# A change to a kernel

A Trainium2 kernel in raw Bass. Each change is traced through the code before it is run; then its result is given, and at the end why.

## The inputs

From the reference program:

~~~python
kernel_name = 'mk_decoder_postln_d1_seqx_r8_d112e0'
~~~

The reference program's inputs, by name, type and shape:

~~~text
x: float32 [4, 256, 128]
ctx_1024: float32 [4, 256, 128]
mask_BxSxS2_if1: int32 [4, 256, 256]
L0_attn_Wq: float32 [128, 128]
L0_attn_Wk: float32 [128, 128]
L0_attn_Wv: float32 [128, 128]
L0_attn_Wo: float32 [128, 128]
L0_attn_b_o: float32 [128]
L0_attn_rel_k_emb: float32 [65, 8]
L0_attn_rel_v_emb: float32 [65, 8]
L0_xattn_Wq: float32 [128, 128]
L0_xattn_bq: float32 [128]
L0_xattn_Wk: float32 [128, 128]
L0_xattn_bk: float32 [128]
L0_xattn_Wv: float32 [128, 128]
L0_xattn_bv: float32 [128]
L0_xattn_Wo: float32 [128, 128]
L0_xattn_bo: float32 [128]
L0_ffn_w1_w: float32 [512, 128]
L0_ffn_w1_s: float32 [512]
L0_ffn_w2_w: float32 [512, 128]
L0_ffn_w2_s: float32 [512]
L0_ffn_h1_w: float32 [512, 512]
L0_ffn_h1_s: float32 [512]
L0_ffn_h2_w: float32 [512, 512]
L0_ffn_h2_s: float32 [512]
L0_ffn_w3_w: float32 [128, 512]
L0_ffn_w3_s: float32 [128]
~~~

## The kernel

This version passes the check below. Parts that the changes do not touch are left out, as marked.

~~~python
from contextlib import ExitStack
import concourse.bass as bass
from concourse import mybir
F32 = mybir.dt.float32
BF16 = mybir.dt.bfloat16
I32 = mybir.dt.int32
ALU = mybir.AluOpType
ACT = mybir.ActivationFunctionType
AX = mybir.AxisListType
P = 128
B, S, D = 4, 256, 128
H, DK = 16, 8
G, K4 = 4, 4
PAIRS = H // 2
STACK = [(0, 0), (0, 1), (0, 2), (1, 0), (1, 1), (2, 0)]
SHIFT = len(STACK) * DK
WIDE = 128
TOK = B * S
NT = TOK // P
HID = 512
NO = HID // P
MAX_REL = 32
NREL = 2 * MAX_REL + 1
BLK = 64
WIN = [0, 32, 96, 128]
VWIN = WIN + [(w + P) % S for w in WIN]
EPS = 1e-5
NEG = -1.0e9
HALO = 384
BH = B * H
VC = DK + 1
HI, MID, LO = range(P, P + 3)
LAST, FIRST = P + 3, P + 4
WQ, WK, WV, WO = range(4)
ROW_BO, ROW_XBV, ROW_XBO, ROW_S3 = range(4)
COL_XBQ, COL_XBK, COL_S1, COL_S2, COL_H1, COL_H2 = 0, 1, 2, 2 + NO, 2 + 2 * NO, 2 + 3 * NO
def build(nc, x, xT, ctxT, mask, consts, ones, w_self, relk, relv, relv_far, w_cross, vectors, columns,
          w1, w2, h1, h2, w3, out):
    with ExitStack() as ctx:
        def sb(name, shape, dt=F32, stack=ctx):
            return stack.enter_context(nc.sbuf_tensor(name, shape, dt))
        def sem(name):
            return ctx.enter_context(nc.semaphore(name))
        ps = ctx.enter_context(nc.psum_tensor("ps", [P, 8, 512], F32))
        con = sb("con", [P, P + 8])
        ident = con[:, 0:P]
        w_sb = sb("w_sb", [P, 4, D])
        xw_sb = sb("xw_sb", [P, 4, D])
        rows = sb("rows", [P, 4, D])
        cols = sb("cols", [P, 2 + 4 * NO])
        kT = sb("kT", [P, TOK])
        v_nat = sb("v_nat", [P, NT, D])
        near = sb("near", [P, S, BH])
        rv = sb("rv", [P, P * DK + WIDE - 2 * DK])
        pvs = sb("pvs", [P, 2, BH, VC])
        half_pow = sb("half_pow", [P, NT])
        mv = sb("mv", [P, 3, NT, 2])
        rstd = sb("rstd", [P, 3, NT])
        stats = sb("stats", [P, NT, 6])
        early = ExitStack()
        table = sb("table", [P, 2 * P], BF16, stack=early)
        rvfar = sb("rvfar", [P, 4, DK], stack=early)
        q_st = sb("q_st", [P, PAIRS, 2, B, S], BF16, stack=early)
        k_st = sb("k_st", [P, 2, PAIRS, 2, 2 * S], BF16, stack=early)
        V_RUN = 2 * B * 2 * H * 2 * VC
# ... lines 66 to 73 left out
        mt = sb("mt", [3 * H, B, S], BF16, stack=early)
        with ExitStack() as projecting:
            relraw = sb("relraw", [P, 2 * P], stack=projecting)
            cut_bf = sb("cut_bf", [P, 2, 2 * P], BF16, stack=projecting)
            q_part = sb("q_part", [P, 2, 3, 512], BF16, stack=projecting)
            k_part = sb("k_part", [P, 2, 2, 3, 512], BF16, stack=projecting)
        far = sb("far", [P, 2, 512], stack=early)
        early.close()
        x_nat = sb("x_nat", [P, NT, D])
        mask_sb = sb("mask_sb", [P, NT, S], I32)
        w1_sb = sb("w1_sb", [P, HID])
        w2_sb = sb("w2_sb", [P, HID])
        h1_sb = sb("h1_sb", [P, NO, HID])
        h2_sb = sb("h2_sb", [P, NO, HID])
        w3_sb = sb("w3_sb", [P, NO, D])
        rvo = sb("rvo", [BH, S, DK])
        lsum = sb("lsum", [P, 2, BH])
        num = sb("num", [P, 2, BH, DK])
        catt = sb("catt", [P, 2, BH, DK])
        cattT = sb("cattT", [P, TOK])
        y = sb("y", [P, NT, D])
        xb = sb("xb", [P, 2, NT, D])
        xn = sb("xn", [P, 3, NT, D])
        xnT = sb("xnT", [P, 2, TOK])
        qT = sb("qT", [P, TOK])
        keep = sb("keep", [P, NT, S])
        pen = sb("pen", [P, NT, S])
        sc = sb("sc", [P, NT, S])
        smax = sb("smax", [P, NT])
        ssum = sb("ssum", [P, NT])
        srec = sb("srec", [P, NT])
        silu = sb("silu", [P, 2, 512])
        flat = near[:, :, :].rearrange("p i m -> p (i m)")
        left = flat[:, 0:2 * 512].rearrange("p (n t) -> p n t", n=2)
        at = 2 * 512
        cut = flat[:, at:at + 5 * 2 * P].rearrange("p (n u) -> p n u", n=5)
        at += 5 * 2 * P
        xT_sb = flat[:, at:at + B * HALO].rearrange("p (b j) -> p b j", b=B)
        ctx_sb = flat[:, at + B * HALO:at + B * HALO + TOK]
        hid = flat[:, 0:2 * NO * TOK].rearrange("p (l f o t) -> p l f o t", l=2, f=2, o=NO)
        at = 2 * NO * TOK
        pT = flat[:, at:at + 2 * TOK].rearrange("p (t j i) -> p t j i", t=NT, j=2)
        cT = flat[:, at + 2 * TOK:at + 3 * TOK]
        q_way = nc.dram_tensor("q_way", [2, len(STACK), D, 512], BF16, kind="Internal").ap()
        k_way = nc.dram_tensor("k_way", [2, 2, 3, D, 512], BF16, kind="Internal").ap()
        m_way = nc.dram_tensor("m_way", [B, 3, 2, PAIRS, S], BF16, kind="Internal").ap()
        ld_x = [sem(f"ld_x{n}") for n in range(2)]
        ld_table, ld_cross, ld_relv = sem("ld_table"), sem("ld_cross"), sem("ld_relv")
        ld_tail, ld_weights = sem("ld_tail"), sem("ld_weights")
# ... lines 123 to 148 left out
        xn_done, xnT_ready, xnT_copied = sem("xn_done"), sem("xnT_ready"), sem("xnT_copied")
        qT_ready, qT_copied = sem("qT_ready"), sem("qT_copied")
        xs_ready, xs_max, xs_exp = sem("xs_ready"), sem("xs_max"), sem("xs_exp")
        pT_ready, pT_copied = sem("pT_ready"), sem("pT_copied")
        cT_ready, cT_copied = sem("cT_ready"), sem("cT_copied")
        gate_ready, silu_done, gate_done = sem("gate_ready"), sem("silu_done"), sem("gate_done")
        mid1_ready, mid1_done = sem("mid1_ready"), sem("mid1_done")
        mid2_ready, mid2_done = sem("mid2_ready"), sem("mid2_done")
        ffn_ready, stored = sem("ffn_ready"), sem("stored")
        N_TABLE, N_CROSS, N_RELV, N_TAIL, N_WEIGHTS = 2, 4, 2, 4, 5
        N_Q_WAYS, N_Q_STACK = 3, 2
        N_K_WAYS, N_K_STACK = 1, 6
        CUTS = [("q", 0, 0), ("k", 1, 0), ("q", 0, 1), ("k", 1, 1), ("k", 0, 0), ("k", 0, 1)]
        Q_CUT = [CUTS.index(("q", 0, half)) for half in range(2)]
        K_CUT = [[CUTS.index(("k", side, half)) for half in range(2)] for side in range(2)]
        def heads_of(near, b, half, g):
            return near[:, half * P:(half + 1) * P, :].rearrange("p i (h b) -> p b h i", b=B)[
                :, b, K4 * g:K4 * g + K4, :]
        def units():
            for q in range(B * 2 * G):
                yield q, q // 8, q // G % 2, q % G
        Q_ZERO = 6
        REL_AFTER = [0] + [2] * 6 + [4] + [3] * 5 + [1, 0, 0]
        assert sum(REL_AFTER) == S // 8
        BANKS = ((4, 5, 0, 1), (6, 7, 2, 3))
        block = ctx.enter_context(nc.Block())
        @block.sync
        def _(sp):
            sp.dma_start(w_sb[:], w_self).then_inc(ld_x[0], 16)
            for n in range(2):
                sp.dma_start(xT_sb[:, 2 * n:2 * n + 2, :], xT[:, 2 * n:2 * n + 2, :]).then_inc(ld_x[n], 16)
            for dst, src in ((con, consts), (relraw, relk)):
                sp.dma_start(dst[:], src).then_inc(ld_table, 16)
            for dst, src in ((ctx_sb, ctxT), (xw_sb[:], w_cross), (cols[:], columns),
                             (rows[:], vectors.partition_broadcast(P))):
                sp.dma_start(dst, src).then_inc(ld_cross, 16)
            for side in range(2):
                r = side * BLK + SHIFT
                sp.dma_start(k_st[r:(side + 1) * BLK].rearrange("p f a b j -> p (f a b j)"),
                             ones.partition_broadcast(BLK - SHIFT)).then_inc(ones_placed, 16)
            sp.dma_start(rvfar[:], relv_far).then_inc(ld_relv, 16)
            slide = bass.AP(relv.tensor, 0, [[DK, P], [1, P * DK + WIDE - 2 * DK]])
            sp.dma_start(rv[:], slide).then_inc(ld_relv, 16)
            def write_parts(c):
                what, side, half = CUTS[c]
                sp.wait_ge(parts_done, c + 1)
                if what == "k":
                    sp.dma_start(k_way[side, half].rearrange("m c t -> c m t"),
                                 k_part[:, side, half]).then_inc(parts_out[c], 16)
                    return
                for part in range(3):
                    p0, n = [p for p, _ in STACK].index(part), 3 - part
                    sp.dma_start(q_way[half, p0:p0 + n].rearrange("p c t -> c p t"),
                                 q_part[:, half, part:part + 1, :].to_broadcast([P, n, 512])
                                 ).then_inc(parts_out[c], 16)
            def stack_parts(c):
                what, side, half = CUTS[c]
                sp.wait_ge(parts_out[c], 16 * (N_K_WAYS if what == "k" else N_Q_WAYS))
                if c == 0:
                    sp.wait_ge(zeros_set, 1)
                    sp.wait_ge(zeros_set_pool, 1)
                for e in range(2):
                    if what == "q":
# ... lines 212 to 233 left out
            for b in range(B):
                sp.wait_ge(negm_copied, b + 1)
                sp.dma_start(m_way[b].rearrange("m e a i -> (m e a) i"), mt[:, b, :]).then_inc(shift_out[b], 16)
                sp.wait_ge(shift_out[b], 16)
                if b == 0:
                    sp.wait_ge(rel_ready, S // 8)
                for e in range(2):
                    r = e * BLK + SHIFT
                    sp.dma_start(q_st[r:r + 3, :, e, b, :], m_way[b, :, e]).then_inc(shift_placed[b], 16)
            sp.wait_ge(pv_done, 4 * 8)
            for f in range(2):
                sp.dma_start(x_nat[:, 4 * f:4 * f + 4, :],
                             x.rearrange("(b f p) d -> f p b d", f=2, p=P)[f]).then_inc(ld_tail, 16)
                sp.dma_start(mask_sb[:, 4 * f:4 * f + 4, :],
                             mask.rearrange("(b f p) j -> f p b j", f=2, p=P)[f]).then_inc(ld_tail, 16)
            for dst, src in ((w1_sb[:], w1), (w2_sb[:], w2),
                             (h1_sb[:], h1.rearrange("(k p) o -> p k o", p=P)),
                             (h2_sb[:], h2.rearrange("(k p) o -> p k o", p=P)),
                             (w3_sb[:], w3.rearrange("(k p) o -> p k o", p=P))):
                sp.dma_start(dst, src).then_inc(ld_weights, 16)
            for f in range(2):
                sp.wait_ge(xn_done, 2 * NT + 4 * f + 4)
                sp.dma_start(out.rearrange("(b f p) d -> f p b d", f=2, p=P)[f],
                             xn[:, 2, 4 * f:4 * f + 4, :]).then_inc(stored, 16)
            sp.wait_ge(stored, 16 * 2)
        @block.tensor
        def _(pe):
            mm, turn = nc.tensor.matmul, nc.tensor.transpose
            for n in range(4):
                if n % 2 == 0:
                    pe.wait_ge(ld_x[n // 2], 16 * (2 - n // 2))
                mm(ps[:, n, :], w_sb[:, (WQ, WK)[n % 2], :], xT_sb[:, n // 2 * 2:n // 2 * 2 + 2, 0:S],
                   start=True, stop=True).then_inc(proj_ready, 1)
            pe.wait_ge(ld_cross, 16 * N_CROSS)
            for n in range(2):
                mm(ps[:, 6 + n, :], xw_sb[:, WK, :], ctx_sb[:, n * 512:(n + 1) * 512],
                   start=True, stop=True).then_inc(kT_ready, 1)
            for n in range(2 * B):
                b, side = n // 2, n % 2
# ... lines 273 to 321 left out
            def turn_maxima(b):
                pe.wait_ge(negm_done, b + 1)
                for half in range(2):
                    last = turn(ps[0:3 * H, 2, half * P:(half + 1) * P], negm_st[:, half, b, :], ident)
                last.then_inc(negm_turned, 1)
# ... lines 327 to 348 left out
            def vw_run(b, side, half, h):
                at = (((b * 2 + side) * 2 + half) * H + h) * 2 * VC
                return vw[:, at:at + WIDE]
# ... lines 352 to 391 left out
            values(*before)
            def relative_values(job):
                if job >= 4:
                    pe.wait_ge(relv_even, job - 3)
                    pe.wait_ge(relv_odd, job - 3)
                for e in range(16):
                    n = 16 * job + e
                    o = 2 * n - WIN[2 * n // BLK]
                    r0 = (P - 2 - o) * DK
                    last = mm(ps[:, job % 4, e * 2 * DK:e * 2 * DK + WIDE],
                              near[:, 2 * n:2 * n + 2, :].rearrange("p i m -> p (i m)"),
                              rv[:, r0:r0 + WIDE], start=True, stop=True)
                last.then_inc(relv_ready, 1)
            def turn_relative_values(f):
                pe.wait_ge(relv_even, 4 * f + 4)
                pe.wait_ge(relv_odd, 4 * f + 4)
                for d in range(DK):
                    last = turn(ps[:, BANKS[f][0], d * BH:(d + 1) * BH], rvo[:, f * P:(f + 1) * P, d],
                                con[0:BH, 0:BH])
                last.then_inc(relv_turned, 1)
            def turn_heads(f):
                pe.wait_ge(catt_done, f + 1)
                for b in range(B):
                    last = turn(ps[:, BANKS[f][1], b * P:(b + 1) * P],
                                catt[:, f, b * H:(b + 1) * H, :].rearrange("p h d -> p (h d)"), ident)
                last.then_inc(cattT_ready, 1)
            def attention_out(f):
                pe.wait_ge(cattT_copied, f + 1)
                for b in range(B):
                    t = 4 * f + b
                    last = mm(ps[:, BANKS[f][0], b * D:(b + 1) * D], cattT[:, t * P:(t + 1) * P], w_sb[:, WO, :],
                              start=True, stop=True)
                last.then_inc(att_ready, 1)
            def turn_x(layer, f):
                for b in range(B):
                    t = 4 * f + b
                    pe.wait_ge(xn_done, NT * layer + t + 1)
                    last = turn(ps[:, BANKS[f][1 + layer], b * P:(b + 1) * P], xn[:, layer, t, :], ident)
                last.then_inc(xnT_ready, 1)
            def cross_q(f):
                pe.wait_ge(xnT_copied, f + 1)
                mm(ps[:, BANKS[f][0], :], xw_sb[:, WQ, :], xnT[:, 0, f * 512:(f + 1) * 512],
                   start=True, stop=True).then_inc(qT_ready, 1)
            def cross_scores(f):
                pe.wait_ge(relv_even, 4 * f + 4 + 2 * (1 - f))
                pe.wait_ge(relv_odd, 4 * f + 4 + 2 * (1 - f))
                pe.wait_ge(qT_copied, f + 1)
                for b in range(B):
                    t = 4 * f + b
                    last = mm(ps[:, BANKS[f][2 + b // 2], b % 2 * S:(b % 2 + 1) * S], qT[:, t * P:(t + 1) * P],
                              kT[:, b * S:(b + 1) * S], start=True, stop=True)
                    if b % 2:
                        last.then_inc(xs_ready, 1)
            def turn_probabilities(f):
                for b in range(B):
                    t = 4 * f + b
                    pe.wait_ge(xs_exp, t + 1)
                    for jh in range(2):
                        last = turn(ps[:, BANKS[f][b // 2], (b % 2 * 2 + jh) * P:(b % 2 * 2 + jh + 1) * P],
                                    sc[:, t, jh * P:(jh + 1) * P], ident)
                    if b % 2:
                        last.then_inc(pT_ready, 1)
            def cross_values(f):
                pe.wait_ge(xv_biased, 2)
                for b in range(B):
                    pe.wait_ge(pT_copied, 2 * f + b // 2 + 1)
                    for jh in range(2):
                        last = mm(ps[:, BANKS[f][2], b * P:(b + 1) * P], v_nat[:, 2 * b + jh, :],
                                  pT[:, 4 * f + b, jh, :], start=(jh == 0), stop=(jh == 1))
                last.then_inc(cT_ready, 1)
            def cross_out(f):
                pe.wait_ge(cT_copied, f + 1)
                for b in range(B):
                    t = 4 * f + b
                    last = mm(ps[:, BANKS[f][3], b * D:(b + 1) * D], cT[:, t * P:(t + 1) * P], xw_sb[:, WO, :],
                              start=True, stop=True)
                last.then_inc(xatt_ready, 1)
            def gate(f, o):
                if f == 0 and o == 0:
                    pe.wait_ge(ld_weights, 16 * N_WEIGHTS)
                if o == 0:
                    pe.wait_ge(xnT_copied, 3 + f)
                if o >= 2:
                    pe.wait_ge(gate_done, 4 * f + o - 1)
                for e, w in ((0, w1_sb), (1, w2_sb)):
                    last = mm(ps[:, BANKS[f][o % 2 * 2 + e], :], w[:, o * P:(o + 1) * P],
                              xnT[:, 1, f * 512:(f + 1) * 512], start=True, stop=True)
                last.then_inc(gate_ready, 1)
            def hidden(layer, f, o):
                w, given, ready = ((h1_sb, gate_done, mid1_ready), (h2_sb, mid1_done, mid2_ready))[layer]
                pe.wait_ge(given, NO * (f + 1))
                for k in range(NO):
                    last = mm(ps[:, BANKS[f][o], :], w[:, k, o * P:(o + 1) * P],
                              hid[:, layer, f, k, :], start=(k == 0), stop=(k == NO - 1))
                last.then_inc(ready, 1)
            def network_out(f):
                if f == 0:
                    pe.wait_ge(w3_scaled, 1)
                pe.wait_ge(mid2_done, NO * (f + 1))
                for b in range(B):
                    for k in range(NO):
                        last = mm(ps[:, BANKS[f][0], b * D:(b + 1) * D], hid[:, 0, f, k, b * P:(b + 1) * P],
                                  w3_sb[:, k, :], start=(k == 0), stop=(k == NO - 1))
                last.then_inc(ffn_ready, 1)
            for job in range(5):
                relative_values(job)
            turn_relative_values(0)
            relative_values(5)
# ... lines 500 to 539 left out
        def _(act):
            run = nc.scalar.activation
            act.wait_ge(ld_table, 16 * N_TABLE)
            for half in range(2):
                act.wait_ge(proj_ready, 2 * half + 1)
                run(q_part[:, half, 0, :], ps[:, 2 * half, :], ACT.Copy).then_inc(upper_done, 1)
                act.wait_ge(proj_ready, 2 * half + 2)
                for side, bias in ((1, con[:, FIRST:FIRST + 1]), (0, con[:, LAST:LAST + 1])):
                    run(k_part[:, side, half, 0, :], ps[:, 2 * half + 1, :], ACT.Identity,
                        bias=bias).then_inc(upper_done, 1)
            act.wait_ge(ld_cross, 16 * N_CROSS)
            for n in range(2):
                act.wait_ge(kT_ready, n + 1)
                run(kT[:, n * 512:(n + 1) * 512], ps[:, 6 + n, :], ACT.Identity,
                    bias=cols[:, COL_XBK:COL_XBK + 1]).then_inc(kT_copied, 1)
            act.wait_ge(ones_set, 1)
            for n in range(2 * B):
                b, side = n // 2, n % 2
                act.wait_ge(v_ready, n + 1)
                for half in range(2):
                    last = run(vw_at[:, b, side, half, :, :, 0:DK].rearrange("p h e d -> p e h d"),
# ... lines 561 to 563 left out
            for n in range(2):
                act.wait_ge(xv_ready, n + 1)
                run(v_nat[:, 4 * n:4 * n + 4, :].rearrange("p t d -> p (t d)"), ps[:, 4 + n, :],
                    ACT.Copy).then_inc(xv_copied, 1)
            def copy_maxima(b):
                act.wait_ge(negm_turned, b + 1)
                run(mt[:, b, :], ps[0:3 * H, 2, 0:S], ACT.Copy).then_inc(negm_copied, 1)
            for n in range(S // 8):
                if n == sum(REL_AFTER[:2 * G]):
                    copy_maxima(0)
                act.wait_ge(rel_ready, n + 1)
                run(near[:, 8 * n:8 * n + 8, :].rearrange("p i m -> p (i m)"), ps[:, 6 + n % 2, :],
                    ACT.Copy).then_inc(rel_copied, 1)
            for q, b, half, g in units():
                act.wait_ge(far_ready, q + 1)
                if q >= 2:
                    act.wait_ge(pv_done, q - 1)
                run(far[:, q % 2, :], ps[:, 5 + q % 2, :], ACT.Exp, scale=float(DK) ** -0.5).then_inc(exp_far, 1)
                if q % 8 == 0 and b + 1 < B:
                    copy_maxima(b + 1)
                act.wait_ge(near_added, q + 1)
                tile = heads_of(near, b, half, g)
                run(tile, tile, ACT.Exp, scale=float(DK) ** -0.5).then_inc(exp_near, 1)
            def odd_values(job):
                act.wait_ge(relv_ready, job + 1)
                run(rvo[:, 32 * job + 1:32 * (job + 1):2, :],
                    ps[BH:P, job % 4, 0:32 * DK].rearrange("p (i e d) -> p i e d", e=2, d=DK)[:, :, 0, :],
                    ACT.Copy).then_inc(relv_odd, 1)
            def copy_half(to, f, bank, ready, count, done, bias=None):
                act.wait_ge(ready, count)
                o, i = to[:, f * 512:(f + 1) * 512], ps[:, BANKS[f][bank], :]
                if bias is None:
                    run(o, i, ACT.Copy).then_inc(done, 1)
                else:
                    run(o, i, ACT.Identity, bias=bias).then_inc(done, 1)
            def copy_heads(f):
                copy_half(cattT, f, 1, cattT_ready, f + 1, cattT_copied)
            def copy_x(layer, f):
                copy_half(xnT[:, layer, :], f, 1 + layer, xnT_ready, 2 * layer + f + 1, xnT_copied)
            def copy_q(f):
                copy_half(qT, f, 0, qT_ready, f + 1, qT_copied, cols[:, COL_XBQ:COL_XBQ + 1])
            def cross_exp(f):
                for t in range(4 * f, 4 * f + 4):
                    act.wait_ge(xs_max, t // 2 + 1)
                    run(sc[:, t, :], sc[:, t, :], ACT.Exp, bias=smax[:, t:t + 1],
                        accum_out=ssum[:, t:t + 1]).then_inc(xs_exp, 1)
            def copy_probabilities(f):
                for n in range(2):
                    act.wait_ge(pT_ready, 2 * f + n + 1)
                    t = 4 * f + 2 * n
                    run(pT[:, t:t + 2, :, :].rearrange("p t j i -> p (t j i)"), ps[:, BANKS[f][n], :],
                        ACT.Copy).then_inc(pT_copied, 1)
            def copy_context(f):
                copy_half(cT, f, 2, cT_ready, f + 1, cT_copied)
            def silu_gate(f, o):
                n = NO * f + o
                act.wait_ge(gate_ready, n + 1)
                if n >= 2:
                    act.wait_ge(gate_done, n - 1)
                run(silu[:, n % 2, :], ps[:, BANKS[f][o % 2 * 2], :], ACT.Silu,
                    scale=cols[:, COL_S1 + o:COL_S1 + o + 1]).then_inc(silu_done, 1)
            def gelu(layer, f, o):
                ready, done, c = ((mid1_ready, mid1_done, COL_H1), (mid2_ready, mid2_done, COL_H2))[layer]
                act.wait_ge(ready, NO * f + o + 1)
                run(hid[:, 1 - layer, f, o, :], ps[:, BANKS[f][o], :], ACT.Gelu,
                    scale=cols[:, c + o:c + o + 1]).then_inc(done, 1)
            for job in range(5):
                odd_values(job)
            copy_heads(0)
            for job in range(5, 8):
                odd_values(job)
            copy_x(0, 0)
# ... lines 636 to 660 left out
        def _(pool):
            nc.gpsimd.memset(vw[:], 1.0).then_inc(ones_set, 1)
            nc.gpsimd.memset(q_st[:, Q_ZERO:].rearrange("p a e b i -> p (a e b i)").bitcast(F32), 0.0
                             ).then_inc(zeros_set_pool, 1)
            nc.gpsimd.memset(half_pow[:], -0.5).then_inc(pool_step, 1)
            pool.wait_ge(ld_relv, 16 * N_RELV)
            for b in range(B):
# ... lines 668 to 680 left out
            pool.wait_ge(pool_step, 1)
            def reciprocal_deviation(layer, f):
                n = 2 * layer + f
                pool.wait_ge(ln_var, n + 1)
                r = rstd[:, layer, 4 * f:4 * f + 4]
                nc.gpsimd.tensor_scalar(r, mv[:, layer, 4 * f:4 * f + 4, 1], EPS, None, ALU.add
                                        ).then_inc(pool_step, 1)
                pool.wait_ge(pool_step, 2 + n)
                nc.gpsimd.tensor_tensor(r, r, half_pow[:, 4 * f:4 * f + 4], ALU.pow).then_inc(ln_rstd, 1)
            pool.wait_ge(ld_cross, 16 * N_CROSS)
            pool.wait_ge(ld_tail, 16 * N_TAIL)
            nc.gpsimd.tensor_tensor(xb[:, 0], x_nat[:], rows[:, ROW_BO:ROW_BO + 1, :].to_broadcast([P, NT, D]),
                                    ALU.add).then_inc(xb_done, 1)
            for f in range(2):
                t = slice(4 * f, 4 * f + 4)
                nc.gpsimd.tensor_scalar(pen[:, t, :], mask_sb[:, t, :], 0.0, NEG, ALU.is_equal, ALU.mult
                                        ).then_inc(mask_used, 1)
                pool.wait_ge(mask_used, 2 * f + 1)
                nc.gpsimd.tensor_scalar(keep[:, t, :], pen[:, t, :], 0.0, None, ALU.is_equal
                                        ).then_inc(mask_used, 1)
            pool.wait_ge(ld_weights, 16 * N_WEIGHTS)
            nc.gpsimd.tensor_tensor(w3_sb[:], w3_sb[:], rows[:, ROW_S3:ROW_S3 + 1, :].to_broadcast([P, NO, D]),
                                    ALU.mult).then_inc(w3_scaled, 1)
            for f in range(2):
                reciprocal_deviation(0, f)
# ... lines 706 to 714 left out
        def _(dve):
            v = nc.vector
            steps = [0]
            def settle(ins):
                steps[0] += 1
                ins.then_inc(dve_step, 1)
                dve.wait_ge(dve_step, steps[0])
            def col(c):
                return con[:, c:c + 1]
            v.memset(q_st[:, 0:Q_ZERO].rearrange("p a e b i -> p (a e b i)").bitcast(F32), 0.0).then_inc(zeros_set, 1)
            def cut_parts(whole, rest, parts):
                settle(v.tensor_copy(parts[0], whole))
                settle(v.tensor_tensor(rest, whole, parts[0], ALU.subtract))
                settle(v.tensor_copy(parts[1], rest))
                return v.tensor_tensor(parts[2], rest, parts[1], ALU.subtract)
            def cut_projection(c):
                what, side, half = CUTS[c]
                if what == "q":
                    dve.wait_ge(upper_done, 3 * half + 1)
                    parts = [q_part[:, half, m, :] for m in range(3)]
                    settle(v.tensor_tensor(left[:, c % 2, :], ps[:, 2 * half, :], parts[0], ALU.subtract))
                else:
                    dve.wait_ge(upper_done, 3 * half + 3)
                    parts = [k_part[:, side, half, m, :] for m in range(3)]
                    settle(v.scalar_tensor_tensor(left[:, c % 2, :], ps[:, 2 * half + 1, :], col((LAST, FIRST)[side]),
                                                  parts[0], ALU.add, ALU.subtract))
                settle(v.tensor_copy(parts[1], left[:, c % 2, :]))
                v.tensor_tensor(parts[2], left[:, c % 2, :], parts[1], ALU.subtract).then_inc(parts_done, 1)
            def cut_table():
                settle(v.tensor_scalar(cut[:, 0, :], relraw[:], relraw[:, 0:1], None, ALU.subtract))
                settle(cut_parts(cut[:, 0, :], cut[:, 1, :], [cut_bf[:, 0, :], cut_bf[:, 1, :], cut[:, 2, :]]))
                settle(v.tensor_scalar(cut[:, 3, :], cut_bf[:, 0, :], col(HI), None, ALU.mult))
                settle(v.scalar_tensor_tensor(cut[:, 4, :], cut_bf[:, 1, :], col(MID), cut[:, 3, :], ALU.mult, ALU.add))
                v.scalar_tensor_tensor(table[:], cut[:, 2, :], col(LO), cut[:, 4, :],
                                       ALU.mult, ALU.add).then_inc(table_done, 1)
            dve.wait_ge(ld_table, 16 * N_TABLE)
            for c in range(len(CUTS)):
                cut_projection(c)
                if c == 2:
                    cut_table()
            def maxima(b, half, g):
                u = (2 * b + half) * G + g
                for pair in range(2):
                    n, h = 2 * u + pair, K4 * g + 2 * pair
                    dve.wait_ge(nat_ready, n + 1)
                    v.tensor_reduce(mq[:, half, b, h:h + 2], ps[:, n % 2, :].rearrange("p (h j) -> p h j", h=2),
                                    AX.X, ALU.max).then_inc(nat_read, 1)
                dve.wait_ge(dist_ready, u + 1)
                v.tensor_reduce(mr[:, half, b, K4 * g:K4 * g + K4],
                                ps[:, 2, 0:K4 * 66].rearrange("p (h r) -> p h r", h=K4),
                                AX.X, ALU.max).then_inc(dist_read, 1)
            def shift(b):
                dve.wait_ge(dist_read, 8 * (b + 1))
                settle(v.scalar_tensor_tensor(negm[:, :, b, :], mq[:, :, b, :], -1.0, mr[:, :, b, :],
                                              ALU.mult, ALU.subtract))
                st = [negm_st[:, :, b, m * H:(m + 1) * H].rearrange("p f (e a) -> p f a e", e=2) for m in range(3)]
                def by_pair(t):
                    return t.rearrange("p f (a e) -> p f a e", e=2)
# ... lines 773 to 777 left out
                settle(v.tensor_copy(st[2], by_pair(negm[:, :, b, :])))
                dve.nop().then_inc(negm_done, 1)
            def add_relative(q, b, half, g):
                dve.wait_ge(near_ready, q + 1)
                if q == 0:
                    dve.wait_ge(rel_copied, S // 8)
                tile = heads_of(near, b, half, g)
                v.tensor_tensor(tile, ps[:, 3 + q % 2, :].rearrange("p (k i) -> p k i", k=K4), tile,
                                ALU.add).then_inc(near_added, 1)
            def copy_values(q, b, half):
                dve.wait_ge(pv_done, q + 1)
                for e in range(2):
                    r = slice(e * BLK, (e + 1) * BLK)
                    last = v.tensor_copy(pvs[r, half, b * H:(b + 1) * H, :],
                                         ps[r, 7, 0:2 * VC * H].rearrange("p (h e d) -> p h e d", e=2, d=VC)[:, :, e, :])
                last.then_inc(pv_copied, 1)
# ... lines 794 to 806 left out
            copy_values(4 * 8 - 1, B - 1, 1)
            def even_values(job):
                dve.wait_ge(relv_ready, job + 1)
                v.tensor_copy(rvo[:, 32 * job:32 * (job + 1):2, :],
                              ps[0:BH, job % 4, 0:32 * DK].rearrange("p (i e d) -> p i e d", e=2, d=DK)[:, :, 1, :]
                              ).then_inc(relv_even, 1)
            def heads_out(f):
                dve.wait_ge(relv_turned, f + 1)
                for b in range(B):
                    turned = ps[:, BANKS[f][0], :].rearrange("p (d h b) -> p b h d", d=DK, b=B)[:, b]
                    last = v.tensor_tensor(num[:, f, b * H:(b + 1) * H, :], turned,
                                           pvs[:, f, b * H:(b + 1) * H, 0:DK], ALU.add)
                settle(last)
                v.tensor_tensor(catt[:, f], num[:, f], lsum[:, f, :].unsqueeze(2).to_broadcast([P, BH, DK]),
                                ALU.mult).then_inc(catt_done, 1)
            def norm(layer, f):
                ready, bank, base = ((att_ready, 0, xb[:, 0]), (xatt_ready, 3, xb[:, 1]),
                                     (ffn_ready, 0, xn[:, 1]))[layer]
                t0 = slice(4 * f, 4 * f + 4)
                if layer == 0:
                    dve.wait_ge(xb_done, 1)
                if layer == 1:
                    dve.wait_ge(xb_done, 2 + f)
                    dve.wait_ge(xs_exp, 4 * f + 4)
                    settle(v.reciprocal(srec[:, t0], ssum[:, t0]))
                dve.wait_ge(ready, f + 1)
                src = ps[:, BANKS[f][bank], :].rearrange("p (t d) -> p t d", t=4)
                if layer == 1:
                    for b in range(B):
                        t = 4 * f + b
                        last = v.scalar_tensor_tensor(y[:, t, :], src[:, b, :], srec[:, t:t + 1], base[:, t, :],
                                                      ALU.mult, ALU.add)
                else:
                    last = v.tensor_tensor(y[:, t0, :], src, base[:, t0, :], ALU.add)
                settle(last)
                for t in range(4 * f, 4 * f + 4):
                    last = v.bn_stats(stats[:, t, :], y[:, t, :])
                settle(last)
                for t in range(4 * f, 4 * f + 4):
                    last = v.bn_aggr(mv[:, layer, t, :], stats[:, t, :])
                last.then_inc(ln_var, 1)
                dve.wait_ge(ln_rstd, 2 * layer + f + 1)
                for t in range(4 * f, 4 * f + 4):
                    v.tensor_scalar(xn[:, layer, t, :], y[:, t, :], mv[:, layer, t, 0:1],
                                    rstd[:, layer, t:t + 1], ALU.subtract, ALU.mult).then_inc(xn_done, 1)
            def mask_scores(f):
                dve.wait_ge(mask_used, 2 * f + 2)
                for n in range(2):
                    dve.wait_ge(xs_ready, 2 * f + n + 1)
                    two = slice(4 * f + 2 * n, 4 * f + 2 * n + 2)
                    settle(v.scalar_tensor_tensor(
                        sc[:, two, :], ps[:, BANKS[f][2 + n], :].rearrange("p (t j) -> p t j", t=2),
                        float(D) ** -0.5, keep[:, two, :], ALU.mult, ALU.mult))
                    settle(v.tensor_tensor(sc[:, two, :], sc[:, two, :], pen[:, two, :], ALU.add))
                    v.tensor_reduce(smax[:, two], sc[:, two, :], AX.X, ALU.max, negate=True).then_inc(xs_max, 1)
            def gated(f, o):
                n = NO * f + o
                dve.wait_ge(silu_done, n + 1)
                v.scalar_tensor_tensor(hid[:, 0, f, o, :], ps[:, BANKS[f][o % 2 * 2 + 1], :],
                                       cols[:, COL_S2 + o:COL_S2 + o + 1], silu[:, n % 2, :],
                                       ALU.mult, ALU.mult).then_inc(gate_done, 1)
            dve.wait_ge(pv_copied, 2 * B)
            for job in range(5):
                even_values(job)
                if job == 0:
                    settle(v.reciprocal(lsum[:], pvs[:, :, :, DK]))
            heads_out(0)
            even_values(5)
            even_values(6)
            norm(0, 0)
            even_values(7)
            heads_out(1)
            mask_scores(0)
            norm(0, 1)
            norm(1, 0)
            mask_scores(1)
            for o in range(NO):
                gated(0, o)
            norm(1, 1)
            for o in range(NO):
                gated(1, o)
            norm(2, 0)
            norm(2, 1)
def kernel(**inputs):
    import ml_dtypes
    import numpy as np
    import concourse.bacc as bacc
    from concourse.bass_utils import run_bass_kernel_spmd
    a = {k.replace("L0_", ""): np.asarray(v) for k, v in inputs.items()}
    tokens = a["x"].reshape(TOK, D)
    around = [j % S for j in range(HALO)]
    clipped = [min(max(u - (P - 1), -MAX_REL), MAX_REL) + MAX_REL for u in range(2 * P + WIDE // DK)]
    far_rows = [[(0 if (w + P) + c >= S else NREL - 1) for w in WIN] for c in range(P)]
    consts = np.zeros((P, P + 8), np.float32)
    consts[:, :P] = np.eye(P, dtype=np.float32)
    consts[:, LAST] = np.repeat(a["attn_rel_k_emb"][-1], H)
    consts[:, FIRST] = np.repeat(a["attn_rel_k_emb"][0], H)
    for r in range(P):
        if r % BLK < SHIFT:
            consts[r, HI + STACK[r % BLK // DK][1]] = 1
    def columns(s):
        return s.reshape(-1, P).T
    def side_by_side(*weights):
        return np.stack([a[w].T for w in weights], 1)
    order = np.arange(D).reshape(PAIRS, 2, DK).transpose(2, 1, 0).reshape(-1)
    w_self = side_by_side("attn_Wq", "attn_Wk", "attn_Wv", "attn_Wo")
    w_self[:, :WV] = w_self[:, :WV, order]
    arrays = dict(
        x=tokens, xT=a["x"].transpose(2, 0, 1)[:, :, around],
        ctxT=a["ctx_1024"].reshape(TOK, D).T, mask=a["mask_BxSxS2_if1"].reshape(TOK, S),
        consts=consts, ones=np.ones(PAIRS * B * 2 * S, ml_dtypes.bfloat16),
        w_self=w_self,
        relk=np.tile(a["attn_rel_k_emb"][clipped[:2 * P]].T, (H, 1)),
        relv=a["attn_rel_v_emb"][clipped], relv_far=a["attn_rel_v_emb"][far_rows],
        w_cross=side_by_side("xattn_Wq", "xattn_Wk", "xattn_Wv", "xattn_Wo"),
        vectors=np.stack([a["attn_b_o"], a["xattn_bv"], a["xattn_bo"], a["ffn_w3_s"]]),
        columns=np.concatenate([columns(a[n]) for n in (
            "xattn_bq", "xattn_bk", "ffn_w1_s", "ffn_w2_s", "ffn_h1_s", "ffn_h2_s")], 1),
        w1=a["ffn_w1_w"].T, w2=a["ffn_w2_w"].T, h1=a["ffn_h1_w"].T, h2=a["ffn_h2_w"].T, w3=a["ffn_w3_w"].T)
    arrays = {k: np.ascontiguousarray(v) for k, v in arrays.items()}
    nc = bacc.Bacc("TRN2", target_bir_lowering=False, num_devices=1)
    ap = {k: nc.dram_tensor("in_" + k, v.shape, mybir.dt.from_np(v.dtype), kind="ExternalInput").ap()
          for k, v in arrays.items()}
    result = nc.dram_tensor("out", (TOK, D), F32, kind="ExternalOutput").ap()
    build(nc, *(ap.get(n) for n in (
        "x", "xT", "ctxT", "mask", "consts", "ones", "w_self", "relk", "relv", "relv_far",
        "w_cross", "vectors", "columns", "w1", "w2", "h1", "h2", "w3")), result)
    r = run_bass_kernel_spmd(nc, [{"in_" + k: v for k, v in arrays.items()}], core_ids=[0])
    return r.results[0]["out"].reshape(B, S, D)
~~~

## The check

Each version is built for the chip and then run in the instruction-level simulator with its race detector on. The run must end, and the outputs must be finite and agree with the reference within bounds. A version can fail by a data race, a semaphore race, a deadlock, NaN or inf, wrong values, a read of memory that it has not written, or a refusal by the build. The simulator fills memory that was never written with NaN and refuses most reads of bytes that still belong to an earlier tile. The race detector takes semaphore waits and drains, with what follows from them, as order. Queue order serves between TensorE's matmuls and transposes, except in the row-tile case below; on another engine it does not order a compute instruction's write after an earlier compute instruction's read, whatever the distance. It also counts as data races, when nothing orders them, two engines on one PSUM bank and 32-partition quadrant, reads included; two matmuls from different row tiles of one tiling mode into one bank and quadrant; and two Pool instructions in which different Q7 cores both read or both write the same 16 partitions, the cores being counted from each operand's start partition. A wait on an engine's compute instruction covers its earlier compute instructions. Most reads of SBUF or PSUM bytes last written under another tensor's name are refused, padding included.

## Change 1, to the kernel above

~~~diff
--- before.py
+++ after.py
@@ -3,6 +3,7 @@
 from concourse import mybir
 F32 = mybir.dt.float32
 BF16 = mybir.dt.bfloat16
+F32R = mybir.dt.float32r
 I32 = mybir.dt.int32
 ALU = mybir.AluOpType
 ACT = mybir.ActivationFunctionType
@@ -26,6 +27,7 @@
 VWIN = WIN + [(w + P) % S for w in WIN]
 EPS = 1e-5
 NEG = -1.0e9
+PASSES = [(0, 0), (0, 1), (1, 0)]
 HALO = 384
 BH = B * H
 VC = DK + 1
@@ -50,9 +52,9 @@
         cols = sb("cols", [P, 2 + 4 * NO])
         kT = sb("kT", [P, TOK])
         v_nat = sb("v_nat", [P, NT, D])
-        near = sb("near", [P, S, BH])
         rv = sb("rv", [P, P * DK + WIDE - 2 * DK])
         pvs = sb("pvs", [P, 2, BH, VC])
+        silu = sb("silu", [P, 2, 512])
         half_pow = sb("half_pow", [P, NT])
         mv = sb("mv", [P, 3, NT, 2])
         rstd = sb("rstd", [P, 3, NT])
@@ -77,32 +79,37 @@
             cut_bf = sb("cut_bf", [P, 2, 2 * P], BF16, stack=projecting)
             q_part = sb("q_part", [P, 2, 3, 512], BF16, stack=projecting)
             k_part = sb("k_part", [P, 2, 2, 3, 512], BF16, stack=projecting)
+            with ExitStack() as big:
+                near = sb("near", [P, S, BH], stack=big)
+            with ExitStack() as big:
+                hid = sb("hid", [P, 2, 2, 2, NO, 512], F32R, stack=big)
         far = sb("far", [P, 2, 512], stack=early)
         early.close()
-        x_nat = sb("x_nat", [P, NT, D])
+        xb = sb("xb", [P, 2, NT, D])
         mask_sb = sb("mask_sb", [P, NT, S], I32)
-        w1_sb = sb("w1_sb", [P, HID])
-        w2_sb = sb("w2_sb", [P, HID])
-        h1_sb = sb("h1_sb", [P, NO, HID])
-        h2_sb = sb("h2_sb", [P, NO, HID])
+        W_ALL = 2 * HID + 2 * NO * HID
+        with ExitStack() as whole:
+            w_whole = sb("w_whole", [P, W_ALL], stack=whole)
+        w_part = [sb("w_lower", [P, W_ALL], F32R)]
+        w_part.insert(0, sb("w_upper", [P, W_ALL], F32R))
+        W1, W2, H1, H2 = 0, HID, 2 * HID, 2 * HID + NO * HID
         w3_sb = sb("w3_sb", [P, NO, D])
-        rvo = sb("rvo", [BH, S, DK])
         lsum = sb("lsum", [P, 2, BH])
-        num = sb("num", [P, 2, BH, DK])
         catt = sb("catt", [P, 2, BH, DK])
         cattT = sb("cattT", [P, TOK])
         y = sb("y", [P, NT, D])
-        xb = sb("xb", [P, 2, NT, D])
         xn = sb("xn", [P, 3, NT, D])
-        xnT = sb("xnT", [P, 2, TOK])
-        qT = sb("qT", [P, TOK])
+        x2T = sb("x2T", [P, 2, TOK], F32R)
+        xnT = [catt[:].rearrange("p f m d -> p (f m d)"), cattT]
+        qT = cattT
         keep = sb("keep", [P, NT, S])
-        pen = sb("pen", [P, NT, S])
+        pen = mask_sb[:].bitcast(F32)
         sc = sb("sc", [P, NT, S])
+        rvo = sc[0:BH].rearrange("p t j -> p (t j)").rearrange("p (i d) -> p i d", d=DK)
         smax = sb("smax", [P, NT])
         ssum = sb("ssum", [P, NT])
         srec = sb("srec", [P, NT])
-        silu = sb("silu", [P, 2, 512])
+        gelu_out = sc[:].rearrange("p t j -> p (t j)").rearrange("p (o t) -> p o t", o=NO)
         flat = near[:, :, :].rearrange("p i m -> p (i m)")
         left = flat[:, 0:2 * 512].rearrange("p (n t) -> p n t", n=2)
         at = 2 * 512
@@ -110,8 +117,8 @@
         at += 5 * 2 * P
         xT_sb = flat[:, at:at + B * HALO].rearrange("p (b j) -> p b j", b=B)
         ctx_sb = flat[:, at + B * HALO:at + B * HALO + TOK]
-        hid = flat[:, 0:2 * NO * TOK].rearrange("p (l f o t) -> p l f o t", l=2, f=2, o=NO)
-        at = 2 * NO * TOK
+        at = 3 * NO * TOK
+        hid3 = flat[:, 0:NO * TOK].rearrange("p (f o t) -> p f o t", f=2, o=NO)
         pT = flat[:, at:at + 2 * TOK].rearrange("p (t j i) -> p t j i", t=NT, j=2)
         cT = flat[:, at + 2 * TOK:at + 3 * TOK]
         q_way = nc.dram_tensor("q_way", [2, len(STACK), D, 512], BF16, kind="Internal").ap()
@@ -152,6 +159,7 @@
         pT_ready, pT_copied = sem("pT_ready"), sem("pT_copied")
         cT_ready, cT_copied = sem("cT_ready"), sem("cT_copied")
         gate_ready, silu_done, gate_done = sem("gate_ready"), sem("silu_done"), sem("gate_done")
+        gate_read, x2_cut, mid1_cut, weights_cut = sem("gate_read"), sem("x2_cut"), sem("mid1_cut"), sem("weights_cut")
         mid1_ready, mid1_done = sem("mid1_ready"), sem("mid1_done")
         mid2_ready, mid2_done = sem("mid2_ready"), sem("mid2_done")
         ffn_ready, stored = sem("ffn_ready"), sem("stored")
@@ -242,13 +250,13 @@
                     sp.dma_start(q_st[r:r + 3, :, e, b, :], m_way[b, :, e]).then_inc(shift_placed[b], 16)
             sp.wait_ge(pv_done, 4 * 8)
             for f in range(2):
-                sp.dma_start(x_nat[:, 4 * f:4 * f + 4, :],
+                sp.dma_start(xb[:, 0, 4 * f:4 * f + 4, :],
                              x.rearrange("(b f p) d -> f p b d", f=2, p=P)[f]).then_inc(ld_tail, 16)
                 sp.dma_start(mask_sb[:, 4 * f:4 * f + 4, :],
                              mask.rearrange("(b f p) j -> f p b j", f=2, p=P)[f]).then_inc(ld_tail, 16)
-            for dst, src in ((w1_sb[:], w1), (w2_sb[:], w2),
-                             (h1_sb[:], h1.rearrange("(k p) o -> p k o", p=P)),
-                             (h2_sb[:], h2.rearrange("(k p) o -> p k o", p=P)),
+            for dst, src in ((w_whole[:, W1:W2], w1), (w_whole[:, W2:H1], w2),
+                             (w_whole[:, H1:H2].rearrange("p (k o) -> p k o", k=NO), h1.rearrange("(k p) o -> p k o", p=P)),
+                             (w_whole[:, H2:].rearrange("p (k o) -> p k o", k=NO), h2.rearrange("(k p) o -> p k o", p=P)),
                              (w3_sb[:], w3.rearrange("(k p) o -> p k o", p=P))):
                 sp.dma_start(dst, src).then_inc(ld_weights, 16)
             for f in range(2):
@@ -430,7 +438,7 @@
                 last.then_inc(xnT_ready, 1)
             def cross_q(f):
                 pe.wait_ge(xnT_copied, f + 1)
-                mm(ps[:, BANKS[f][0], :], xw_sb[:, WQ, :], xnT[:, 0, f * 512:(f + 1) * 512],
+                mm(ps[:, BANKS[f][0], :], xw_sb[:, WQ, :], xnT[0][:, f * 512:(f + 1) * 512],
                    start=True, stop=True).then_inc(qT_ready, 1)
             def cross_scores(f):
                 pe.wait_ge(relv_even, 4 * f + 4 + 2 * (1 - f))
@@ -468,21 +476,26 @@
                 last.then_inc(xatt_ready, 1)
             def gate(f, o):
                 if f == 0 and o == 0:
-                    pe.wait_ge(ld_weights, 16 * N_WEIGHTS)
+                    pe.wait_ge(weights_cut, 1)
                 if o == 0:
-                    pe.wait_ge(xnT_copied, 3 + f)
+                    pe.wait_ge(x2_cut, f + 1)
                 if o >= 2:
-                    pe.wait_ge(gate_done, 4 * f + o - 1)
-                for e, w in ((0, w1_sb), (1, w2_sb)):
-                    last = mm(ps[:, BANKS[f][o % 2 * 2 + e], :], w[:, o * P:(o + 1) * P],
-                              xnT[:, 1, f * 512:(f + 1) * 512], start=True, stop=True)
+                    pe.wait_ge(gate_read, 4 * f + o - 1)
+                for e, w in ((0, W1), (1, W2)):
+                    for n, (m, a) in enumerate(PASSES):
+                        last = mm(ps[:, BANKS[f][o % 2 * 2 + e], :], w_part[m][:, w + o * P:w + (o + 1) * P],
+                                  x2T[:, a, f * 512:(f + 1) * 512], start=(n == 0), stop=(n == 2))
                 last.then_inc(gate_ready, 1)
             def hidden(layer, f, o):
-                w, given, ready = ((h1_sb, gate_done, mid1_ready), (h2_sb, mid1_done, mid2_ready))[layer]
-                pe.wait_ge(given, NO * (f + 1))
+                w, given, ready = ((H1, gate_done, mid1_ready), (H2, mid1_cut, mid2_ready))[layer]
                 for k in range(NO):
-                    last = mm(ps[:, BANKS[f][o], :], w[:, k, o * P:(o + 1) * P],
-                              hid[:, layer, f, k, :], start=(k == 0), stop=(k == NO - 1))
+                    c = w + k * HID + o * P
+                    pe.wait_ge(given, NO * f + k + 1)
+                    if k == 0 and f == 0 and o == 0:
+                        pe.wait_ge(weights_cut, 2 + layer)
+                    for n, (m, a) in enumerate(PASSES):
+                        last = mm(ps[:, BANKS[f][o], :], w_part[m][:, c:c + P], hid[:, layer, f, a, k, :],
+                                  start=(k == 0 and n == 0), stop=(k == NO - 1 and n == 2))
                 last.then_inc(ready, 1)
             def network_out(f):
                 if f == 0:
@@ -490,7 +503,7 @@
                 pe.wait_ge(mid2_done, NO * (f + 1))
                 for b in range(B):
                     for k in range(NO):
-                        last = mm(ps[:, BANKS[f][0], b * D:(b + 1) * D], hid[:, 0, f, k, b * P:(b + 1) * P],
+                        last = mm(ps[:, BANKS[f][0], b * D:(b + 1) * D], hid3[:, f, k, b * P:(b + 1) * P],
                                   w3_sb[:, k, :], start=(k == 0), stop=(k == NO - 1))
                 last.then_inc(ffn_ready, 1)
             for job in range(5):
@@ -599,7 +612,7 @@
             def copy_heads(f):
                 copy_half(cattT, f, 1, cattT_ready, f + 1, cattT_copied)
             def copy_x(layer, f):
-                copy_half(xnT[:, layer, :], f, 1 + layer, xnT_ready, 2 * layer + f + 1, xnT_copied)
+                copy_half(xnT[layer], f, 1 + layer, xnT_ready, 2 * layer + f + 1, xnT_copied)
             def copy_q(f):
                 copy_half(qT, f, 0, qT_ready, f + 1, qT_copied, cols[:, COL_XBQ:COL_XBQ + 1])
             def cross_exp(f):
@@ -625,7 +638,10 @@
             def gelu(layer, f, o):
                 ready, done, c = ((mid1_ready, mid1_done, COL_H1), (mid2_ready, mid2_done, COL_H2))[layer]
                 act.wait_ge(ready, NO * f + o + 1)
-                run(hid[:, 1 - layer, f, o, :], ps[:, BANKS[f][o], :], ACT.Gelu,
+                if layer == 0 and f == 1:
+                    act.wait_ge(mid1_cut, o + 1)
+                dst = gelu_out[:, o, :] if layer == 0 else hid3[:, f, o, :]
+                run(dst, ps[:, BANKS[f][o], :], ACT.Gelu,
                     scale=cols[:, c + o:c + o + 1]).then_inc(done, 1)
             for job in range(5):
                 odd_values(job)
@@ -689,7 +705,7 @@
                 nc.gpsimd.tensor_tensor(r, r, half_pow[:, 4 * f:4 * f + 4], ALU.pow).then_inc(ln_rstd, 1)
             pool.wait_ge(ld_cross, 16 * N_CROSS)
             pool.wait_ge(ld_tail, 16 * N_TAIL)
-            nc.gpsimd.tensor_tensor(xb[:, 0], x_nat[:], rows[:, ROW_BO:ROW_BO + 1, :].to_broadcast([P, NT, D]),
+            nc.gpsimd.tensor_tensor(xb[:, 0], xb[:, 0], rows[:, ROW_BO:ROW_BO + 1, :].to_broadcast([P, NT, D]),
                                     ALU.add).then_inc(xb_done, 1)
             for f in range(2):
                 t = slice(4 * f, 4 * f + 4)
@@ -814,10 +830,10 @@
                 dve.wait_ge(relv_turned, f + 1)
                 for b in range(B):
                     turned = ps[:, BANKS[f][0], :].rearrange("p (d h b) -> p b h d", d=DK, b=B)[:, b]
-                    last = v.tensor_tensor(num[:, f, b * H:(b + 1) * H, :], turned,
+                    last = v.tensor_tensor(catt[:, f, b * H:(b + 1) * H, :], turned,
                                            pvs[:, f, b * H:(b + 1) * H, 0:DK], ALU.add)
                 settle(last)
-                v.tensor_tensor(catt[:, f], num[:, f], lsum[:, f, :].unsqueeze(2).to_broadcast([P, BH, DK]),
+                v.tensor_tensor(catt[:, f], catt[:, f], lsum[:, f, :].unsqueeze(2).to_broadcast([P, BH, DK]),
                                 ALU.mult).then_inc(catt_done, 1)
             def norm(layer, f):
                 ready, bank, base = ((att_ready, 0, xb[:, 0]), (xatt_ready, 3, xb[:, 1]),
@@ -859,17 +875,39 @@
                         float(D) ** -0.5, keep[:, two, :], ALU.mult, ALU.mult))
                     settle(v.tensor_tensor(sc[:, two, :], sc[:, two, :], pen[:, two, :], ALU.add))
                     v.tensor_reduce(smax[:, two], sc[:, two, :], AX.X, ALU.max, negate=True).then_inc(xs_max, 1)
+            def cut_in_two(whole, upper, lower):
+                settle(v.tensor_copy(upper, whole))
+                return v.tensor_tensor(lower, whole, upper, ALU.subtract)
+            def cut_weights(c0, c1):
+                return cut_in_two(w_whole[:, c0:c1], w_part[0][:, c0:c1], w_part[1][:, c0:c1])
+            def cut_x(f):
+                dve.wait_ge(xnT_copied, 3 + f)
+                t = slice(f * 512, (f + 1) * 512)
+                cut_in_two(xnT[1][:, t], x2T[:, 0, t], x2T[:, 1, t]).then_inc(x2_cut, 1)
             def gated(f, o):
                 n = NO * f + o
                 dve.wait_ge(silu_done, n + 1)
-                v.scalar_tensor_tensor(hid[:, 0, f, o, :], ps[:, BANKS[f][o % 2 * 2 + 1], :],
-                                       cols[:, COL_S2 + o:COL_S2 + o + 1], silu[:, n % 2, :],
-                                       ALU.mult, ALU.mult).then_inc(gate_done, 1)
+                both = silu[:, n % 2, :]
+                v.scalar_tensor_tensor(both, ps[:, BANKS[f][o % 2 * 2 + 1], :],
+                                       cols[:, COL_S2 + o:COL_S2 + o + 1], both,
+                                       ALU.mult, ALU.mult).then_inc(gate_read, 1)
+                dve.wait_ge(gate_read, n + 1)
+                cut_in_two(both, hid[:, 0, f, 0, o, :], hid[:, 0, f, 1, o, :]).then_inc(gate_done, 1)
+            def cut_hidden(f, o):
+                dve.wait_ge(mid1_done, NO * f + o + 1)
+                cut_in_two(gelu_out[:, o, :], hid[:, 1, f, 0, o, :], hid[:, 1, f, 1, o, :]).then_inc(mid1_cut, 1)
             dve.wait_ge(pv_copied, 2 * B)
             for job in range(5):
                 even_values(job)
                 if job == 0:
                     settle(v.reciprocal(lsum[:], pvs[:, :, :, DK]))
+                    dve.wait_ge(ld_weights, 16 * N_WEIGHTS)
+                    cut_weights(W1, H1).then_inc(weights_cut, 1)
+                else:
+                    c = H1 + (job - 1) * 2 * HID
+                    last = cut_weights(c, c + 2 * HID)
+                    if job % 2 == 0:
+                        last.then_inc(weights_cut, 1)
             heads_out(0)
             even_values(5)
             even_values(6)
@@ -880,11 +918,17 @@
             norm(0, 1)
             norm(1, 0)
             mask_scores(1)
+            cut_x(0)
             for o in range(NO):
                 gated(0, o)
             norm(1, 1)
+            cut_x(1)
+            for o in range(NO):
+                cut_hidden(0, o)
             for o in range(NO):
                 gated(1, o)
+            for o in range(NO):
+                cut_hidden(1, o)
             norm(2, 0)
             norm(2, 1)
 def kernel(**inputs):
~~~

### Trace

Step 1. The hunks, in order.
- F32R dtype and `PASSES` are added.
- `near` moves above the projection buffers, `hid` takes the same bytes, and `silu` becomes persistent.
- Tail buffers: `w_whole`/`w_lower`/`w_upper`, `x2T`; `xnT` and `qT` sit on `catt`/`cattT`, `pen` on `mask_sb`, `rvo` and `gelu_out` on `sc`.
- `hid3`, `pT`, `cT` are views of `near`, with `at = 3 * NO * TOK`.
- New semaphores: `gate_read`, `x2_cut`, `mid1_cut`, `weights_cut`.
- SP loads into `xb[:, 0]` and `w_whole`.
- PE: `cross_q`, `gate`, `hidden`, `network_out`.
- ACT: `copy_x`, `gelu`. Pool: in-place add on `xb`.
- DVE: `heads_out` in place, `cut_*` functions, `gated`, and a new call order.

Step 2. Space. Persistent bytes: 544 + 3·2048 + 72 + 4096 + 4096 + 4544 + 4608 + 4096 + 32 + 192 + 96 + 192 = 28712. Early: 512 + 128 + 32768 + 32768, about 18.9 KB if `vw` is F32, small maxima buffers, and `mt` 2048. That ends near 118900, though some declarations are left out. Projection adds 20480, so `near` starts near 139400 and ends near 204900, below about 208 KiB. Tail: 8192 + 8192 + 20480 + 20480 + 2048 + 512 + 4096·3 + 12288 + 8192·3 + 96 ends at 137864, below `near`. Nothing printed contradicts a fit, but the margin rests on unseen declarations.

Step 3. Weight cut. `w_lower` is allocated first and lands on `w_whole`; `w_part = [w_upper, w_lower]`. `cut_in_two` copies to upper, settles, then writes whole minus upper over whole at the same addresses. Job 0 covers columns 0..1024 and raises `weights_cut` to 1. Jobs 1 and 2 cover 1024..3072 (count 2), and jobs 3 and 4 cover 3072..5120 (count 3). `gate` waits 1 and `hidden` waits `2 + layer`. Every matmul operand is written under its own F32R name. The products upper·upper, upper·lower and lower·upper match `PASSES`. Closed.

Step 4. `catt` and `cattT`. `copy_x(0, f)` overwrites `catt[:, f]` after `turn_x(0, f)`, which depends on `turn_heads(f)`. `copy_q(f)` overwrites its half of `cattT` after `cross_q(f)`, behind `attention_out(f)`. `copy_x(1, f)` depends on `norm(1, f)`, hence on the scores having read `qT`. `cut_x` waits `xnT_copied` 3 + f. Ordered.

Step 5. `rvo` on `sc`. 8·256 = 256·8 elements. DVE runs `heads_out(1)`, waiting `relv_turned` 2, before `mask_scores(0)` writes `sc`. Closed by that wait. `pen` is written in place of the mask, element for element, and `keep` waits on it with `mask_used`.

Step 6. `pT` starts at element 12288 of `near`, the ground of relative job 6; `cT` is in job 7. ACT passes `odd_values(7)` before `copy_x(0, 0)`, so PE has finished reading those rows before any probability copy that depends on it. `hid[:, 1, 1]` covers `pT` and `cT`, but `cut_hidden(1, o)` follows `norm(1, 1)`, which waits `xatt_ready` 2. `hid3` covers `hid[:, 0, 0]`, read by `hidden(0, 0, *)` before any `mid2_ready`. Closed.

Step 7. `silu` in place. `gated` multiplies into `both`, waits `gate_read` n + 1, cuts, and increments `gate_done`. `silu_gate` n ≥ 2 waits `gate_done` n − 1, so slot n%2 is free.

Step 8. `gate` banks. Indices into `BANKS[f]`: o=0 uses 0,1; o=1 uses 2,3; o=2 uses 0,1; o=3 uses 2,3. `gate(f, 2)` waits `gate_read` 4f+1 and `gate(f, 3)` waits 4f+2. Each covers DVE's read, and `silu_done` carries ACT's read. Sound.

Step 9. `hidden(0, f, 0)`. The removed line is `pe.wait_ge(given, NO * (f + 1))`, which held PE until all four gate products had been read. Its place is taken by `pe.wait_ge(given, NO * f + k + 1)` inside the k loop. Does k = 0 still cover the bank it writes? It writes `ps[:, BANKS[f][0], :]` with start, after `gate_done` ≥ 4f+1 only. That bank was last written by `gate(f, 2)`, e=0, and its reader is `silu_gate(f, 2)`, followed by `gated(f, 2)`, whose `gate_done` is 4f+3.
For f=1: `hidden(0, 1, 0)`, k=0 waits 5, k=1 waits 6, k=2 waits 7. The read of bank 6 by `silu_gate(1, 2)` is covered only at k=2. The six matmuls of k=0 and k=1 have no printed order after it. For f=0 the bank is 4 and the counts are 1, 2, 3. PE has already seen `gate_read` 4f+2 for `gate(f, 3)`, and `gated` n=1 is issued after the cut of n=0, so the wait of 4f+1 adds nothing.

Step 10. Can something else order it? PE's calls between `gate(f, 3)` and `hidden(0, f, 0)` are left out. For f=0, a `turn_x(1, 1)` in between would cover it, since `norm(1, 1)` follows `gated(0, 3)`. For f=1, `hidden(1, 0)` waits `mid1_cut` of at most 4, raised before `gated(1, 0)`, so it would not cover it. Only something like `network_out(0)` behind ACT's later gelus could. The Trainium skill's PSUM page says that TensorE writing while ScalarE reads one bank and quadrant is a collision, and that hardware does not arbitrate. Overwriting an unread product would also damage values.

Step 11. Layer 1. `hidden(1, f, 0)`, k=0 waits `mid1_cut` 4f+1, and bank 0 was read by `gelu(0, f, 0)`. By k=3 all four are cut, before bank 1 is touched. Safe.

Step 12. Queue cycles. `cut_hidden(0, *)` now precedes `gated(1, *)` and follows `cut_x(1)`. If PE placed `hidden(1, 0)` before `turn_x(1, 1)`, or all of `gate(1)` before `hidden(0, 0)`, a deadlock would follow. Those orders are left out and stay open. Likewise `gelu_out` over `sc` needs `turn_probabilities(1)` earlier than `hidden(0, 0)` on PE.

Step 13. Weighing. Space, aliasing and cuts close where printed. The weakened wait leaves PE's write to `BANKS[f][0]` unordered against ACT's read in `silu_gate(f, 2)`, for two values of f, and only unseen placement could cover both. The forecast is a PSUM data race reported by the detector; deadlock from unseen orders is second.

Verdict before the run: it fails with a data race (chance of passing: 15 in 100).

### Result

The version failed with a data race.

~~~text
PsumBankConflict: PSUM bank conflict (core 0): PE WRITE(ps) and the earlier Activation READ(ps) both use PSUM bank 4, partitions 0-31, and nothing orders them: the earlier instruction is Activation instruction #157 and engine PE is only synchronized with Activation instructions through #156.
Prior Instruction I-2500 : ACT Activation wait:S[gate_done]>=1 out=[dt.float32@silu_set:[[1024, 128], [1, 512]]] in=[dt.float32@ps_set+2048:[[4096, 128], [1, 512]], 0, dt.float32@cols_set+4:[[18, 128], [1, 1]], 0] func=ActivationFunctionType.Silu  update:S[silu_done]++1
Current Instruction I-1830 :  PE Matmult wait:S[weights_cut]>=2 out=[dt.float32@ps_set+2048:[[4096, 128], [1, 512]]] in=[dt.float32r@hid_set:[[16384, 128], [1, 512]], dt.float32r@w_upper_set+1024:[[5120, 128], [1, 128]]] start_tensor_calc=True stop_tensor_calc=False tile_size=(128, 128) tile_position=(0, 0) 
~~~

## Trying a fix

Step 9: the message's PE Matmult on bank 4, waiting `weights_cut` 2, is `hidden(0, 0, 0)`; Activation #157, waiting `gate_done` 1, is `silu_gate(0, 2)`. A repair supplies `gate_read` 4f + 3 before k = 0, for both f; later k waits stay.

~~~diff
--- before.py
+++ after.py
@@ -489,4 +489,6 @@
             def hidden(layer, f, o):
                 w, given, ready = ((H1, gate_done, mid1_ready), (H2, mid1_cut, mid2_ready))[layer]
+                if layer == 0 and o == 0:
+                    pe.wait_ge(gate_read, NO * f + 3)
                 for k in range(NO):
                     c = w + k * HID + o * P
~~~

`gated(f, 2)` raises `gate_read` to 4f + 3 after waiting for the Silu's `silu_done`, so the bank read is finished before k = 0. No cycle is added, since k = 2 already waits for `gate_done` 4f + 3 from the same product. Bank index 1 and later banks follow the full count. The main risk is a hidden fault in the left-out call orders, such as `gelu_out` over `sc` before the probabilities are turned, or a deadlock. Chance of passing: 80 in 100.

The patched version passed the check.

The run confirms the added wait for `hidden(0, f, 0)` in build and simulator; the patched version was not run on a chip. It cures the fault: `gate_read` 4f + 3 is exactly the count of `gated(f, 2)`. It gives up only the overlap of the k = 0 and k = 1 products of `o == 0` with that step. The f = 1 case never showed as a failure, so its need was not tested alone.

## Why change 1 failed

The deciding rule, in the check and the Trainium skill's PSUM page, is that PE and ACT may not be on one bank and quadrant without an order. Before the change, the wait for `gate_done` of `NO * (f + 1)` ahead of the k loop gave that order.

A chip is exposed too: by the PSUM page overlapping accesses raise `PSUM_COLLISION` and give wrong reads, and a late Silu would read the overwritten product. Actual overlap there was not run.

The trace in hindsight. The forecast was right. Step 9 decided it, and its reading and counts hold.

Step 10 rested on left-out PE lines, and the result settles that nothing there covers f=0. The matching bank 6 case for f=1 was not run as a failure; the repair covers it as well.

The patched version, which differs from the failing one only by the added wait, settles step 12's possible deadlocks and its doubt over `gelu_out` and `sc`, as well as step 2's fit in space, for build and simulator. It has none of those faults.

To carry over. When one wait for all producers is split into a wait per k step, list what the old wait also protected, above all earlier readers of the PSUM bank that the first `start=True` matmul overwrites. Then check that the first, smallest count, or another wait ahead of that matmul, still covers them.
